# A change to a kernel

A Trainium2 kernel in raw Bass. Each change is traced through the code before it is run; then its result is given, and at the end why.

## The inputs

From the reference program:

~~~python
kernel_name = 'mk_vit_tower_d1_tok_img768_r4_e8acd8'
~~~

The reference program's inputs, by name, type and shape:

~~~text
x: float32 [64, 3, 224, 224]
L0_tok_freq_weight_h: float32 [16]
L0_tok_freq_weight_w: float32 [9]
L0_tok_proj_w: float32 [192, 432]
L0_tok_proj_b: float32 [192]
L0_tok_cls_token: float32 [1, 1, 192]
L0_tok_position_embeddings: float32 [1, 197, 192]
L0_attn_A_re: float32 [192, 64]
L0_attn_A_im: float32 [192, 64]
L0_attn_B_mat: float32 [192, 64]
L0_attn_C_mat: float32 [192, 64]
L0_attn_delta: float32 [192]
L0_ffn_router_w: float32 [192, 8]
L0_ffn_w_gate: float32 [8, 192, 192]
L0_ffn_w_up: float32 [8, 192, 192]
L0_ffn_w_down: float32 [8, 192, 192]
L0_ffn_ws_gate: float32 [192, 768]
L0_ffn_ws_up: float32 [192, 768]
L0_ffn_ws_down: float32 [768, 192]
L0_ffn_sg_w: float32 [192, 1]
L0_ffn_sg_b: float32 [1]
~~~

## The kernel

This version passes the check below. Parts that the changes do not touch are left out, as marked.

~~~python
from contextlib import ExitStack
import numpy as np
import concourse.bass as bass
from concourse import mybir
F32 = mybir.dt.float32
F16 = mybir.dt.float16
U32 = mybir.dt.uint32
ALU = mybir.AluOpType
ACT = mybir.ActivationFunctionType
B, C, IMG, P = 64, 3, 224, 16
SIDE = IMG // P
NPATCH = SIDE * SIDE
HALF = NPATCH // 2
SEQ = NPATCH + 1
D = 192
# ... lines 16 to 19 left out
NST = 64
E, HE, HS = 8, 192, 768
# ... lines 22 to 39 left out
RW = SKIP + 1 + HALF + TC
# ... lines 41 to 43 left out
BT, NT = 512, 4
LAST_NT = 3
NBLK = NTOK // BT + 1
CLASS_TILE = LAST_NT - 1
NSH = HS // 128
# ... lines 49 to 51 left out
W_EXPERT = 4 * HE + 2 * D
W_COLS = W_SHARED + E * W_EXPERT
UNIT = BT
# ... lines 55 to 62 left out
NU = 60
NLATE = 5
NOW = NBLK - NLATE
PACE = [5, 5, 4] * ((NBLK - 1) // 3) + [8]
XR = 8
# ... lines 68 to 74 stand in the diff
        for s in range(P):
            q = ((-r) % P, (-s) % P)
            if q == (r, s):
                selfs.append((r, s))
            elif (r, s) < q:
                pairs.append(((r, s), q))
    first = [p for p, _ in pairs] + selfs[:2]
    second = [q for _, q in pairs] + selfs[:2]
# ... lines 83 to 137 left out
def clear_corners(nc, tile, done):
    for first, last, width in ((32, 64, TC - 32), (64, HALF, TC - 64)):
        nc.vector.memset(tile[first:last, :, :, width:TC], 0.0).then_inc(done, 1)
def load_toeplitz(queue, pairs, tile, n, landed):
    at, step = n * CG * RW, (2 * RW, CG // 2)
    for first, last, width in BANDS:
        queue.dma_start(tile[first:last, :, :, 0:width].rearrange("p q c t w -> p (q c) (t w)"),
                        bass.AP(pairs.tensor, at + 2 * (SKIP + 1 + first),
                                [(2, last - first), step, (1, 2 * width)])).then_inc(landed, 16)
    queue.dma_start(tile[HALF:HALF + 1].rearrange("p q c t w -> p (q c) (t w)"),
                    bass.AP(pairs.tensor, at + 2 * SKIP, [(RW * D, 1), step, (1, 2 * TC)])).then_inc(landed, 16)
def embed(nc, io, outer, u, area, taps, pairs, resid, cls, consts, early_in, corners, row_out, yc, uc, k0, spare, weights):
    with ExitStack() as ctx:
        def sb(name, shape, dt=F32):
            return ctx.enter_context(nc.sbuf_tensor(name, shape, dt))
        def sem(name):
            return outer.enter_context(nc.semaphore(name))
# ... lines 155 to 207 left out
        s = {name: sem(name) for name in names}
        x_in = [sem(f"x_in{i}") for i in range(NSLOT)]
        e_in = [sem(f"e_in{i}") for i in range(2)]
# ... lines 211 to 384 left out
        def tensor(pe):
# ... lines 386 to 395 left out
            def tap_products(g, m):
                half, n = divmod((g - KG) * GI + m, NCG // 2)
                part = slice(half * NST, (half + 1) * NST)
# ... lines 399 to 441 left out
            def step(ins):
                n[0] += 1
                ins.then_inc(s["vector_done"], 1)
                dve.wait_ge(s["vector_done"], n[0])
# ... lines 446 to 627 left out
        return {"sync": sync, "tensor": tensor, "scalar": scalar, "gpsimd": gpsimd, "vector": vector, "sems": s,
                "class_rows": class_rows, "class_products": class_products, "rows_stored": rows_stored}
def mix(nc, outer, embedded, u, area, pairs, early_in, corners, row_out, spare, io, weights):
    with ExitStack() as ctx:
        def sb(name, shape, dt=F32):
            return ctx.enter_context(nc.sbuf_tensor(name, shape, dt))
        def sem(name):
            return outer.enter_context(nc.semaphore(name))
# ... lines 636 to 642 left out
        t_in = [sem(f"t_in{i}") for i in range(NTAP)]
        conv0, conv1, y0, y1 = (sem(n) for n in ("conv0", "conv1", "y0", "y1"))
        u_ready, out_done = embedded["sems"]["u_ready"], embedded["sems"]["out_done"]
        def channel(n, q, c):
            return n // HG * DH + q * DQ + n % HG * CQ + c
        def sync(sp):
            def load(n):
                if n < HG:
                    load_toeplitz(sp, pairs, early[n % NEARLY], n, early_in[n % NEARLY])
                else:
                    load_toeplitz(sp, pairs, t[n % NTAP], n, t_in[n % NTAP])
# ... lines 654 to 666 left out
        def tensor(pe):
            pe.wait_ge(u_ready, NG + 1)
            pe.wait_ge(out_done, 16 * 2)
            for n in range(NCG):
# ... lines 671 to 683 left out
                for bank, done in enumerate((conv0, conv1)):
# ... lines 685 to 695 left out
                    last.then_inc(done, 1)
# ... lines 697 to 727 left out
        def done(queue):
# ... lines 729 to 740 left out
def load_weights(queue, io, weights, n):
    at, width = weight_pieces()[n]
    queue.dma_start(weights["stage"][n % 2][:, 0:width], io["w_all"][:, at:at + width]).then_inc(weights["in"][n % 2], 16)
def load_constants(nc, io, ctx):
    def sb(name, shape, dt=F32):
        return ctx.enter_context(nc.sbuf_tensor(name, shape, dt))
    k = {"w_r": sb("wrf", [128, 2, E + 1]),
# ... lines 748 to 753 left out
         "in": ctx.enter_context(nc.semaphore("const_in"))}
    return k
def feed_forward(nc, io, embedded, mixing, sums, row_out, weights, resid, cls, routed, parts, out, consts):
    with ExitStack() as ctx:
        t = {"w": [ctx.enter_context(nc.sbuf_tensor(f"ffn_w_{n}", [128, W_COLS], F16)) for n in ("hi", "lo")],
             "ident": consts["ident"],
             "units": ctx.enter_context(nc.sbuf_tensor("units", [128, 2, NU], U32)),
             "expert": ctx.enter_context(nc.sbuf_tensor("expert", [128, NU], F32)),
             "pairs": ctx.enter_context(nc.sbuf_tensor("pairs", [128, 1], U32)),
             "xt": [ctx.enter_context(nc.sbuf_tensor(f"xt{i}", [128, 3, BT], F16)) for i in range(XR)],
# ... lines 764 to 770 stand in the diff
        block = ctx.enter_context(nc.Block())
# ... lines 772 to 832 left out
def shared_expert(nc, io, outer, sems, t, mixing, row_out, weights, resid, cls, routed, out, consts):
    with ExitStack() as ctx:
        def sb(name, shape, dt=F32):
            return ctx.enter_context(nc.sbuf_tensor(name, shape, dt))
        def sem(name):
            return outer.enter_context(nc.semaphore(name))
# ... lines 839 to 843 left out
        ones = sb("ones", [128, 128], F16)
# ... lines 845 to 853 left out
        stage = weights["stage"]
# ... lines 855 to 890 left out
        over = stage[0][:, table_at:table_at + E * NBLK].rearrange("p (e b) -> p e b", e=E)
        units = sb("units_of", [128, E])
        table_at += E * NBLK
        starts = stage[0][:, table_at:table_at + (E + 1) * E].rearrange("p (a e) -> p a e", e=E)
        start = sb("start", [128, E + 1])
        jump = sb("jump", [128, E + 1])
        ge, gj = (stage[1][:, i * NU * (E + 1):(i + 1) * NU * (E + 1)].rearrange("p (u e) -> p u e", u=NU)
# ... lines 898 to 904 stand in the diff
        hf = [sb(f"hf{i}", [128, BT]) for i in range(2)]
# ... lines 906 to 911 left out
        px16 = [psx[:, i].bitcast(F16) for i in range(2)]
# ... lines 913 to 923 stand in the diff
        def schedule(body):
            at = 0
            for p, n in enumerate(PACE):
                body(p, at, n)
                at += n
            assert at == NSH * NOW
        def turn(p):
            return 2 if p and PACE[p - 1] == 4 else 1
        def sync(sp):
            def load(b, q):
                n = patch_tiles(b)
                for half in range(2):
                    at = 1 + half * HALF + b * NT
                    sp.dma_start(hin[q][half * B:(half + 1) * B, 0:n],
                                 resid.rearrange("(b l) d -> b l d", l=SEQ)[:, at:at + n]).then_inc(s[f"rows_in{q}"], 16)
# ... lines 939 to 947 left out
            sp.dma_start(t["class"][:], cls[0:1].to_broadcast([128, D])).then_inc(s["class_in"], 16)
            stage_in(2)
            stage_in(3)
            for b in range(NBLK - 2):
                sp.wait_ge(s["h2_ready"], b + 1)
                load(b + 2, b % 2)
                if b + 2 == NBLK - 1:
                    sp.dma_start(hin[b % 2][:, CLASS_TILE], cls[1:2].to_broadcast([128, D])).then_inc(s["class_in"], 16)
# ... lines 956 to 961 left out
            sp.wait_ge(s["units_ready"], 1)
# ... lines 963 to 972 left out
            for q in range(NR):
                sp.wait_ge(s[f"sent{q}"], 32 * sum(tiles(b) for b in range(q, NBLK, NR)))
        def tensor(pe):
            def transposes(b, nt):
                pe.wait_ge(s["xlo_ready"], b + 1)
                for c in range(3):
                    if c == 2 and b:
                        pe.wait_ge(s["ranks_read"], b)
# ... lines 981 to 983 left out
                    if c:
                        last.then_inc(s["xt_ps"], 1)
            def router(b, nt):
                pe.wait_ge(s["xt_0"], b + 1)
                pe.wait_ge(s["xt_a"], b + 1)
# ... lines 989 to 994 left out
                last.then_inc(s["lg_ps"], 1)
# ... lines 996 to 1004 left out
            def up(c):
                b, m = divmod(c, NSH)
                if c >= 2:
                    pe.wait_ge(s["hf_ready"], c - 1)
                for k, (ps, done) in enumerate(((psg, "g_ps"), (psu, "u_ps"))):
# ... lines 1010 to 1014 left out
                    last.then_inc(s[done], 1)
            def down(c):
                b, m = divmod(c, NSH)
                pe.wait_ge(s["hl_ready"], c + 1)
                for t in range(NT):
                    if m == 0 and t % 2 == 0 and b:
                        pe.wait_ge(s["out_ready"], 2 * (b - 1) + t // 2 + 1)
# ... lines 1022 to 1028 left out
                last.then_inc(s["down"], 1)
# ... lines 1030 to 1035 left out
            def body(p, at, n):
                for i in range(n):
                    c = at + i
                    up(c)
                    if i == turn(p):
                        ranks(p)
                    if c == 2:
                        pe.wait_ge(s["stage_lo"], 4)
                    if c >= 2:
                        down(c - 2)
                    if i == 2 and p + 1 < NBLK:
                        transposes(p + 1, tiles(p + 1))
                    if i == 3 and p + 1 < NBLK:
                        router(p + 1, tiles(p + 1))
# ... lines 1050 to 1052 left out
        def scalar(act):
# ... lines 1054 to 1104 left out
            def body(p, at, n):
                r = p + 1
                for i in range(n):
                    c = at + i
                    silu(c)
                    if c:
                        high(c - 1)
                    if i == 0 and r < NBLK:
                        normal(r, tiles(r))
                        x_high(r, tiles(r))
                    if i == 1:
                        tanh(p, tiles(p))
                    if i == 2 and r < NBLK:
                        x_out(r, tiles(r))
                    if i == 3 and staged_at(p):
                        stage_high(staged_at(p))
            schedule(body)
            high(NSH * NOW - 1)
        def gpsimd(pool):
# ... lines 1124 to 1144 left out
            def send(b, t):
                q = b % NR
                if t == 0:
                    pool.wait_ge(s["slots_ready"], b + 1)
                    if b == NBLK - 1:
                        pool.wait_ge(s["near"], 16 * E)
                    if b:
                        pool.wait_ge(s["carried"], b)
                    nc.gpsimd.tensor_tensor(carry[:], eps[:, 0], eps[:, 0], ALU.add).then_inc(s["carried"], 1)
                for k in range(2):
                    nc.gpsimd.indirect_dma_start(
                        out=routed[:, :], out_offset=bass.IndirectOffsetOnAxis(ap=slot[q][:, k, t:t + 1], axis=0),
                        in_=rows_w[q][:, t, :], in_offset=None, bounds_check=XROWS - 1,
                        oob_is_err=False).then_inc(s[f"sent{q}"], 16)
# ... lines 1159 to 1162 left out
            def body(p, at, n):
                a = p + 2
                if p == FILLED:
                    pool.wait_ge(s["stage_lo"], len(pieces))
                    nc.gpsimd.memset(fill.bitcast(F32), 0.0).then_inc(s["fill_ready"], 1)
                send(p, 0)
                send(p, 1)
                if a < NBLK:
                    rstd(a, tiles(a))
                send(p, 2)
                if a < NBLK:
                    x_low(a, tiles(a))
                if tiles(p) == NT:
                    send(p, 3)
            schedule(body)
        def vector(dve):
# ... lines 1179 to 1181 left out
            nc.vector.tensor_tensor(wr[1][:], wrf[:], wr[0][:], ALU.subtract).then_inc(s["wr_ready"], 1)
# ... lines 1183 to 1204 left out
            def step(ins, b, k):
                ins.then_inc(s["route"], 1)
                dve.wait_ge(s["route"], ROUTE * b + k)
            def logits(b, q, nt):
                dve.wait_ge(s["lg_ps"], b + 1)
# ... lines 1210 to 1216 left out
                nc.vector.tensor_tensor(z[:, 0:nt, 0:1], m8[:, 0:nt, 0:1], m8[:, 0:nt, 1:2],
                                        ALU.subtract).then_inc(s["route"], 1)
# ... lines 1219 to 1234 left out
            def read_ranks(b, nt):
# ... lines 1236 to 1239 left out
                nc.vector.tensor_tensor(base[:], base[:], psx[:, 1, 384 + NT * E:384 + (NT + 1) * E],
                                        ALU.add).then_inc(s["ranks_read"], 1)
                if b == NBLK - 2:
                    dve.wait_ge(s["ranks_read"], b + 1)
                    nc.vector.tensor_copy(base_u[:], base[:]).then_inc(s["units_ready"], 1)
            def slots(b, nt):
                q = b % NR
                dve.wait_ge(s["th_ready"], b + 1)
# ... lines 1248 to 1250 left out
                last.then_inc(s["route"], 1)
# ... lines 1252 to 1261 left out
                dve.wait_ge(s["route"], ROUTE * b + 9)
# ... lines 1263 to 1270 left out
                if b >= NR:
                    dve.wait_ge(s[f"sent{q}"], SENT * (b // NR))
                nc.vector.tensor_copy(slot[q][:, :, 0:nt], slotf[:, :, 0:nt]).then_inc(s["slots_ready"], 1)
            def unit_table():
                k = [1]
                def step(ins):
                    k[0] += 1
                    ins.then_inc(s["table"], 1)
                    dve.wait_ge(s["table"], k[0])
# ... lines 1280 to 1291 left out
                step(nc.vector.tensor_tensor(ge[:], const("unit").unsqueeze(2).to_broadcast(shape),
                                             start[:].unsqueeze(1).to_broadcast(shape), ALU.is_ge))
                step(nc.vector.tensor_tensor(gj[:], ge[:], jump[:].unsqueeze(1).to_broadcast(shape), ALU.mult))
                nc.vector.tensor_reduce(t["expert"][:], ge[:], op=ALU.add, axis=X)
                step(nc.vector.tensor_reduce(rowf[:], gj[:], op=ALU.add, axis=X))
                step(nc.vector.tensor_scalar(t["expert"][:], t["expert"][:], 1.0, None, ALU.subtract))
                nc.vector.scalar_tensor_tensor(out=rowf[:], in0=const("unit"), scalar=float(UNIT), in1=rowf[:],
                                               op0=ALU.mult, op1=ALU.add)
                step(nc.vector.tensor_scalar(colf[:], t["expert"][:], float(E - 1), None, ALU.min))
# ... lines 1301 to 1310 stand in the diff
                dve.wait_ge(s["sg_ready"], c + 1)
                dve.wait_ge(s["u_ps"], c + 1)
                if c >= 2:
                    dve.wait_ge(s["hl_ready"], c - 1)
                nc.vector.scalar_tensor_tensor(out=hf[i][:], in0=psu[:, i], scalar=1.0 / SCALE, in1=sg[i][:],
                                               op0=ALU.mult, op1=ALU.mult).then_inc(s["hf_ready"], 1)
            def low(c):
                dve.wait_ge(s["hh_ready"], c + 1)
                nc.vector.tensor_tensor(hl[c % 2][:], hf[c % 2][:], hh[c % 2][:],
                                        ALU.subtract).then_inc(s["hl_ready"], 1)
            def token_out(b):
                dve.wait_ge(s["down"], NSH * (b + 1))
                for i in range(NT):
# ... lines 1324 to 1327 left out
                    if i % 2:
                        last.then_inc(s["out_ready"], 1)
            nc.vector.tensor_copy(base[:], const("cap")).then_inc(s["table"], 1)
            dve.wait_ge(s["table"], 1)
            def stage_low(n):
# ... lines 1333 to 1335 left out
                nc.vector.scalar_tensor_tensor(out=lo, in0=stage[n % 2][:, 0:width], scalar=SCALE, in1=hi,
                                               op0=ALU.mult, op1=ALU.subtract).then_inc(s["stage_lo"], 1)
# ... lines 1338 to 1344 left out
            def body(p, at, n):
                r = p + 1
                for i in range(n):
                    c = at + i
                    hidden(c)
                    if i == turn(p):
                        read_ranks(p, tiles(p))
                    if c:
                        low(c - 1)
                    if c % NSH == 1 and c > NSH:
                        token_out(c // NSH - 1)
                    if i == 0 and p and staged_at(p - 1):
                        stage_low(staged_at(p - 1))
                    if i == 0 and p and PACE[p - 1] == 4:
                        logits(p, p % 2, tiles(p))
                    if i == turn(p):
                        slots(p, tiles(p))
                    if i == n - 2 and r + 1 < NBLK:
                        add(r + 1, (r + 1) % 2, tiles(r + 1))
                    if i == 4 and r < NBLK:
                        logits(r, r % 2, tiles(r))
                    if i == 3 and p == FILLED + 1:
                        dve.wait_ge(s["fill_ready"], 1)
                        nc.vector.tensor_copy(fill[:, :, XW // 2:XW // 2 + 1],
                                              ids[:, NBLK * NT:(NBLK + 1) * NT].unsqueeze(2)
                                              ).then_inc(s["fill_ready"], 1)
                    if i == 3 and r == NBLK:
                        unit_table()
# ... lines 1373 to 1376 left out
def routed_experts(nc, outer, sems, t, weights, routed, parts):
    with ExitStack() as ctx:
        def sb(name, shape, dt=F32):
            return ctx.enter_context(nc.sbuf_tensor("unit_" + name, shape, dt))
# ... lines 1381 to 1384 left out
        gates = [sb(f"gates{i}", [128, NT]) for i in range(RY)]
        span = sb("span", [128, NT])
# ... lines 1387 to 1398 stand in the diff
        y = [sb(f"yu{i}", [128, NT, D]) for i in range(RY)]
# ... lines 1400 to 1402 left out
        ctx.enter_context(nc.psum_tensor("u_unused", [128, 3, 512], F32))
        pso = ctx.enter_context(nc.psum_tensor("u_out", [128, 2, 512], F32))
        names = ("x_in0", "x_in1", "x_in2", "x_in3", "w_in0", "w_in1", "w_in2", "w_in3", "parts_ready", "meta", "g_ps", "u_ps", "c_ps", "sg0_ready",
# ... lines 1406 to 1427 stand in the diff
        def wait(eng, name, value):
            if not (isinstance(value, int) and value <= 0):
# ... lines 1430 to 1437 stand in the diff
                sp.dma_start(words[:, bass.ds(i * NT, NT)],
                             routed[bass.ds(at, UNIT), XW // 2:RX // 2].rearrange("(t p) d -> p t d", p=128)
                             ).then_inc(s[f"w_in{k}"], 16)
            schedule(n, sp, load)
            return n
        def tensor(pe):
            n = pairs(nc.tensor, pe)
            pe.wait_ge(sems["ranks_read"], NBLK)
            def up(i, k, landed):
                col = table(nc.tensor, 1, i)
                pe.wait_ge(s[f"x_in{k}"], landed)
                x = xt[k]
                wait(pe, "h0_ready", i)
                wait(pe, "h1_ready", i)
                pe.wait_ge(sems["ranks_read"], NBLK)
                for k, (ps, done) in enumerate(((psg, "g_ps"), (psu, "u_ps"), (psc, "c_ps"))):
# ... lines 1454 to 1458 left out
                    last.then_inc(s[done], 1)
            def down(i, q):
                col = table(nc.tensor, 1, i)
                wait(pe, "y_d", i)
                wait(pe, "y_a", i)
                pe.wait_ge(s["h0l_ready"], i + 1)
                pe.wait_ge(s["h1l_ready"], i + 1)
                pe.wait_ge(sems["ranks_read"], NBLK)
                prods = ((h0h, 0, 4 * HE), (h0h, 1, 4 * HE), (h0l, 0, 4 * HE), (h1s, 0, 4 * HE + D),
                         (h1s, 1, 4 * HE + D))
                for k in range(NT):
                    o = pso[:, k // 2, (k % 2) * D:(k % 2 + 1) * D]
                    for m, (h, part, off) in enumerate(prods):
                        last = nc.tensor.matmul(o, h[q][:, k * 128:(k + 1) * 128],
# ... lines 1473 to 1479 stand in the diff
                if not (isinstance(i, int) and i == 0):
                    down(i - 1, 1 - q)
            schedule(n, pe, body)
            down(last_unit(n)[0], 1)
            return n
# ... lines 1485 to 1499 stand in the diff
                act.wait_ge(s["c_ps"], i + 1)
                wait(act, "h1_ready", i)
                nc.scalar.activation(sg1[S], psc[0:H1], ACT.Silu, scale=1.0 / SCALE).then_inc(s["sg1_ready"], 1)
                act.wait_ge(s["h0_ready"], i + 1)
                wait(act, "down", i - 1)
                nc.scalar.copy(h0h[q][:], h0[q][:]).then_inc(s["h0h_ready"], 1)
# ... lines 1506 to 1526 stand in the diff
                        out=parts[:, :], out_offset=bass.IndirectOffsetOnAxis(ap=token[r][:, k:k + 1], axis=0),
                        in_=y[r][:, k, :], in_offset=None, bounds_check=2 * NTOK - 1,
                        oob_is_err=False).then_inc(s[f"sent{r}"], 16)
# ... lines 1530 to 1545 stand in the diff
                nc.vector.scalar_tensor_tensor(out=shift[:].unsqueeze(2), in0=first, scalar=expert,
                                               in1=span[:].unsqueeze(2), op0=ALU.is_equal,
                                               op1=ALU.mult).then_inc(s["parts_ready"], 1)
                nc.vector.scalar_tensor_tensor(out=gate1[:].unsqueeze(2), in0=first, scalar=expert,
                                               in1=word[:, :, 2:3].bitcast(F32), op0=ALU.is_equal,
                                               op1=ALU.mult).then_inc(s["parts_ready"], 1)
                dve.wait_ge(s["parts_ready"], 2 * i + 2)
                wait(dve, f"sent{r}", emptied)
                wait(dve, "y_a", i - 1)
# ... lines 1555 to 1562 stand in the diff
                for k in range(2):
                    last = nc.vector.tensor_scalar(y[r][:, k], pso[:, 0, k * D:(k + 1) * D], gates[r][:, k:k + 1], None,
# ... lines 1565 to 1571 stand in the diff
                nc.vector.scalar_tensor_tensor(out=h0[q][:], in0=psu[:], scalar=1.0 / SCALE, in1=sg0[:], op0=ALU.mult,
                                               op1=ALU.mult).then_inc(s["h0_ready"], 1)
                dve.wait_ge(s["sg1_ready"], i + 1)
                nc.vector.scalar_tensor_tensor(out=h1[q][S], in0=psc[S], scalar=1.0 / SCALE, in1=sg1[S],
                                               op0=ALU.mult, op1=ALU.mult).then_inc(s["h1_ready"], 1)
                dve.wait_ge(s["h0h_ready"], i + 1)
                nc.vector.tensor_tensor(h0l[q][:], h0[q][:], h0h[q][:], ALU.subtract).then_inc(s["h0l_ready"], 1)
# ... lines 1579 to 1590 stand in the diff
        def sb(name, shape, dt=F32):
            return ctx.enter_context(nc.sbuf_tensor("end_" + name, shape, dt))
        def sem(name):
            return outer.enter_context(nc.semaphore("e_" + name))
# ... lines 1595 to 1607 stand in the diff
        pso = ctx.enter_context(nc.psum_tensor("end_out", [128, 2, 512], F32))
        y_in = [sem(f"y_in{i}") for i in range(RING)]
# ... lines 1610 to 1616 stand in the diff
            j, m = divmod(c, NSH)
            return NOW + j, m, tiles(NOW + j)
# ... lines 1619 to 1628 stand in the diff
                for k in range(2):
                    at = k * NTOK + b * BT
                    sp.dma_start(y[i][:, k, 0:n], parts[at:at + n * 128].rearrange("(p t) d -> p t d", t=n)
                                 ).then_inc(y_in[i], 16)
                    if b == LAST:
                        at = k * NTOK + CLASS_ROW
                        sp.dma_start(y[i][0:B, k, CLASS_TILE], parts[at:at + B]).then_inc(y_in[i], 16)
# ... lines 1636 to 1643 left out
            for b in range(NBLK):
                if b >= BEHIND:
                    store(b - BEHIND)
                if b >= RING:
                    sp.wait_ge(stored[(b - RING) % BEHIND], 32 * ((b - RING) // BEHIND + 1))
                load(b)
# ... lines 1650 to 1652 left out
                sp.wait_ge(stored[i], 32 * len(range(i, NBLK, BEHIND)) + (16 if i == LAST % BEHIND else 0))
        def tensor(pe, rounds):
# ... lines 1655 to 1661 stand in the diff
                    for a, (wt, x) in enumerate(prods):
                        last = nc.tensor.matmul(ps[:, c % 2, 0:nt * 128], wt[:, k, cols],
                                                xt[b % XR][:, x, 0:nt * 128], start=(a == 0), stop=(a == 4))
# ... lines 1665 to 1677 stand in the diff
                        last = nc.tensor.matmul(o, hx[c % 2][:, k * 128:(k + 1) * 128], wd[i][:, m],
                                                start=(a == 0 and m == 0 and k % 2 == 0),
                                                stop=(a == 2 and m == NSH - 1), skip_group_check=True)
                last.then_inc(down_ps, 1)
            for c in range(CHUNKS + 2):
                if c < CHUNKS:
                    up(c)
                if c >= 2:
                    down(c - 2)
        def scalar(act):
# ... lines 1688 to 1703 stand in the diff
                i, n = b % RING, patch_tiles(b)
                pool.wait_ge(y_in[i], 32 * (b // RING + 1) + (32 if b == LAST else 0))
# ... lines 1706 to 1708 left out
                                        ALU.add).then_inc(pair_added, 1)
# ... lines 1710 to 1728 stand in the diff
                        out=sums, in0=halves(pso[:, i // 2, (i % 2) * D:(i % 2 + 1) * D]),
                        scalar=alpha[b % XR][:, i:i + 1], in1=sums, op0=ALU.mult, op1=ALU.add)
                    if i % 2 or i == tiles(b) - 1:
                        last.then_inc(out_ready, 1)
            def combine(b):
# ... lines 1734 to 1740 stand in the diff
                total = tile_halves(y[i][:, 0, 0:n])
                nc.vector.tensor_tensor(total, block_sums(t, b), total, ALU.add).then_inc(all_added, 1)
            done = 0
# ... lines 1744 to 1757 left out
def build(nc, io, out):
    taps = nc.dram_tensor("taps", (D, RW), F32, kind="Internal").ap()
    pairs = nc.dram_tensor("tap_pairs", (D // 2, RW, 2), F32, kind="Internal").ap()
# ... lines 1761 to 1764 left out
    with ExitStack() as outer:
# ... lines 1766 to 1768 left out
        weights = {"stage": [outer.enter_context(nc.sbuf_tensor(f"stage{i}", [128, W_EXPERT], F32)) for i in range(2)],
                   "in": [outer.enter_context(nc.semaphore(f"stage_in{i}")) for i in range(2)]}
# ... lines 1771 to 1782 left out
def constants():
# ... lines 1784 to 1789 left out
    iota = np.broadcast_to(np.arange(E, dtype=np.float32), (128, NT, E))
    row = np.arange(128)[:, None]
    slot = row * NT + np.arange(NT)[None]
    last = np.concatenate([row * CLASS_TILE + np.arange(CLASS_TILE)[None], CLASS_TILE * 128 + row, 0 * row], 1)
    ids = [b * BT + slot for b in range(NBLK - 1)] + [(NBLK - 1) * BT + last, NOWHERE + 0 * slot]
    return {"fa": fa, "fx": fx, "signs": signs, "iota": np.ascontiguousarray(iota),
            "ids": np.concatenate(ids, 1).astype(np.uint32), "ctab": table_constants(),
# ... lines 1797 to 1803 stand in the diff
        at += width
    return fields, at
def table_constants():
    fields, total = table_fields()
    t = np.zeros((128, total), np.float32)
    valid = np.ones((128, 2, NT), np.float32)
    valid[B:, 1, CLASS_TILE] = 0.0
    far = (1.0 - valid) * XROWS
# ... lines 1812 to 1818 stand in the diff
def layout(inputs):
    g = {k.replace("L0_", ""): np.asarray(v) for k, v in inputs.items()}
    first, second, _, rest = pixel_fold()
    x = g["x"].reshape(B, C, SIDE, P, SIDE, P).transpose(1, 3, 5, 0, 2, 4).reshape(C, P * P, NG, GT)
# ... lines 1823 to 1872 left out
~~~

## The check

Each version is built for the chip and then run in the instruction-level simulator with its race detector on. The run must end, and the outputs must be finite and agree with the reference within bounds. A version can fail by a data race, a semaphore race, a deadlock, NaN or inf, wrong values, a read of memory that it has not written, or a refusal by the build. The simulator fills memory that was never written with NaN and refuses most reads of bytes that still belong to an earlier tile.

## Change 1, to the kernel above

~~~diff
--- before.py
+++ after.py
@@ -68,7 +68,7 @@
 MAX_UNITS = 2 * NTOK // UNIT + E
 MIN_UNITS = -(-2 * NTOK // UNIT)
 STRAIGHT = MIN_UNITS - 2
-RY = 3
+RY, RL = 6, 4
 def pixel_fold():
     pairs, selfs = [], []
     for r in range(P):
@@ -764,7 +764,8 @@
              "alpha": [ctx.enter_context(nc.sbuf_tensor(f"alpha{i}", [128, NT], F32)) for i in range(XR)],
              "sums": sums, "class": ctx.enter_context(nc.sbuf_tensor("class_sums", [128, D], F32))}
         sems = {name: ctx.enter_context(nc.semaphore(name)) for name in
-                ("units_ready", "ranks_read", "out_ready", "sent0", "sent1", "sent2", "r_sent0", "r_sent1", "r_sent2", "r_y_a", "r_y_d", "r_turn")}
+                ("g_ps", "u_ps", "sg_ready", "hf_ready", "hh_ready", "hl_ready", "down",
+                 "units_ready", "ranks_read", "out_ready", "sent0", "sent1", "sent2", *(f"r_sent{i}" for i in range(RY)), "r_y_a", "r_y_d", "r_turn")}
         shared = shared_expert(nc, io, ctx, sems, t, mixing, row_out, weights, resid, cls, routed, out, consts)
         experts = routed_experts(nc, ctx, sems, t, weights, routed, parts)
         end = finish(nc, ctx, sems, t, weights, parts, out)
@@ -898,7 +899,7 @@
                   for i in range(2))
         rowf = sb("rowf", [128, NU])
         colf = sb("colf", [128, NU])
-        pairs2 = sb("pairs2", [128, NU // 2])
+        pairs2 = sb("pairs2", [128, NU // RL])
         pairf = sb("pairf", [128, 1])
         sg = [sb(f"sg{i}", [128, BT]) for i in range(2)]
         hin = [sb(f"hin{i}", [128, NT, D]) for i in range(2)]
@@ -913,11 +914,10 @@
         names = ("class_in", "oh_ready", "rank_ps", "slots_ready", "last_block",
                  "carried", "table", "fill_ready", "fillers", "near", "stage_hi", "stage_lo", "wrf_hi", "wr_ready", "memsets",
                  "rows_in0", "rows_in1", "h2_ready", "stats_ready", "mv_ready", "nm_ready", "ve_ready", "rs_ready", "nb_ready", "xn_ready",
-                 "xhi_ready", "xlo_ready", "xt_ps", "xt_0", "xt_a", "lg_ps", "route", "th_ready",
-                 "g_ps", "u_ps", "sg_ready", "hf_ready",
-                 "hh_ready", "hl_ready", "down")
+                 "xhi_ready", "xlo_ready", "xt_ps", "xt_0", "xt_a", "lg_ps", "route", "th_ready")
         s = {name: sem("b_" + name) for name in names}
-        s.update((name, sems[name]) for name in ("units_ready", "ranks_read", "out_ready", "sent0", "sent1", "sent2"))
+        s.update((name, sems[name]) for name in ("g_ps", "u_ps", "sg_ready", "hf_ready", "hh_ready", "hl_ready", "down",
+                                                 "units_ready", "ranks_read", "out_ready", "sent0", "sent1", "sent2"))
         ROUTE = 10
         FILLED = NBLK - 5
         SENT = 32 * NT
@@ -1301,10 +1301,10 @@
                 step(nc.vector.tensor_scalar(colf[:], colf[:], float(W_EXPERT), float(W_SHARED), ALU.mult, ALU.add))
                 nc.vector.tensor_copy(t["units"][:, 0], rowf[:]).then_inc(s["units_ready"], 1)
                 nc.vector.tensor_copy(t["units"][:, 1], colf[:]).then_inc(s["units_ready"], 1)
-                step(nc.vector.tensor_tensor(pairs2[:], start[:, E:E + 1].to_broadcast([128, NU // 2]),
+                step(nc.vector.tensor_tensor(pairs2[:], start[:, E:E + 1].to_broadcast([128, NU // RL]),
                                              const("even"), ALU.is_gt))
                 step(nc.vector.tensor_reduce(pairf[:], pairs2[:], op=ALU.add, axis=X))
-                step(nc.vector.tensor_scalar(pairf[:], pairf[:], float(STRAIGHT // 2), None, ALU.subtract))
+                step(nc.vector.tensor_scalar(pairf[:], pairf[:], float(STRAIGHT // RL), None, ALU.subtract))
                 nc.vector.tensor_copy(t["pairs"][:], pairf[:]).then_inc(s["units_ready"], 1)
             def hidden(c):
                 i = c % 2
@@ -1387,12 +1387,12 @@
         shift = sb("shift", [128, NT])
         gate1 = sb("gate_part", [128, NT])
         token = [sb(f"token{i}", [128, NT], U32) for i in range(RY)]
-        XB = 4
+        XB = RL
         xt = [sb(f"xtu{i}", [128, 3, UNIT], F16) for i in range(XB)]
         words = sb("words", [128, NU * NT, 4], U32)
         sg0, sg1 = (weights["stage"][0][:, i * UNIT:(i + 1) * UNIT] for i in range(2))
         h0 = [sb(f"h0_{i}", [128, UNIT]) for i in range(2)]
-        h1 = [sb(f"h1_{i}", [128, UNIT]) for i in range(2)]
+        h1 = [weights["stage"][1][:, i * UNIT:(i + 1) * UNIT] for i in range(2)]
         h0h = [sb(f"h0h{i}", [128, UNIT], F16) for i in range(2)]
         h0l = [sb(f"h0l{i}", [128, UNIT], F16) for i in range(2)]
         h1s = [sb(f"h1s{i}", [128, UNIT], F16) for i in range(2)]
@@ -1406,22 +1406,22 @@
                  "sg1_ready", "h0_ready", "h1_ready", "h0h_ready", "h0l_ready", "h1h_ready", "h1l_ready", "down",
                  "const_ready")
         s = {name: outer.enter_context(nc.semaphore("r_" + name)) for name in names}
-        s.update((name, sems["r_" + name]) for name in ("sent0", "sent1", "sent2", "y_a", "y_d", "turn"))
-        def place(i, q):
-            return (i + 2) % RY if isinstance(i, int) else q
+        s.update((name, sems["r_" + name]) for name in (*(f"sent{i}" for i in range(RY)), "y_a", "y_d", "turn"))
+        def place(i):
+            return (i - STRAIGHT + RL) % RY
         def pairs(eng, queue):
             queue.wait_ge(sems["units_ready"], 4)
-            return eng.value_load(t["pairs"][0:1, 0:1], min_val=(MIN_UNITS - STRAIGHT) // 2,
-                                  max_val=(MAX_UNITS + 1 - STRAIGHT) // 2)
+            return eng.value_load(t["pairs"][0:1, 0:1], min_val=-(-(MIN_UNITS - STRAIGHT) // RL),
+                                  max_val=-(-(MAX_UNITS - STRAIGHT) // RL))
         def schedule(n, eng, body):
             for i in range(STRAIGHT):
-                body(i, i % 2, i % XB, 16 * (i // XB + 1), 64 * ((i - 1) // RY))
+                body(i, i % 2, i % XB, 16 * (i // XB + 1), place(i - 1), 64 * ((i - 1) // RY))
             with eng.Fori(0, n) as j:
-                for i in range(2):
-                    body(2 * j + (STRAIGHT + i), i, i, 16 * j + 16 * (STRAIGHT // XB + 1),
-                         64 * j + 64 * ((STRAIGHT - 1) // RY + i))
+                for i in range(RL):
+                    body(RL * j + (STRAIGHT + i), i % 2, i, 16 * j + 16 * (STRAIGHT // XB + 1), (i - 1) % RL,
+                         64 * j + 64 * ((STRAIGHT - 1) // RY + (i > 0)))
         def last_unit(n):
-            return 2 * n + (STRAIGHT - 1), 64 * n + 64 * ((STRAIGHT - 1) // RY)
+            return RL * n + (STRAIGHT - 1), RL - 1, 64 * n + 64 * ((STRAIGHT - 1) // RY)
         def table(eng, row, i):
             lo, hi = ((0, XROWS - UNIT), (W_SHARED, W_SHARED + (E - 1) * W_EXPERT))[row]
             return eng.value_load(t["units"][0:1, row, bass.ds(i, 1)], min_val=lo, max_val=hi)
@@ -1430,8 +1430,8 @@
                 eng.wait_ge(s[name], value)
         def sync(sp):
             n = pairs(nc.sync, sp)
-            def load(i, q, k, landed, emptied):
-                wait(sp, "h1_ready", i - (XB if isinstance(i, int) else 2) + 1)
+            def load(i, q, k, landed, r, emptied):
+                wait(sp, "h1_ready", i - XB + 1)
                 at = table(nc.sync, 0, i)
                 sp.dma_start_transpose(xt[k][:], routed[bass.ds(at, UNIT), 0:XW // 2].bitcast(F16)
                                        ).then_inc(s[f"x_in{k}"], 16)
@@ -1473,7 +1473,7 @@
                                                 w[part][:, bass.ds(col + off, D)],
                                                 start=(m == 0 and k % 2 == 0), stop=(m == 4), skip_group_check=True)
                 last.then_inc(s["down"], 1)
-            def body(i, q, k, landed, emptied):
+            def body(i, q, k, landed, r, emptied):
                 up(i, k, landed)
                 if isinstance(i, int) and i == 0:
                     pe.wait_ge(sems["out_ready"], 2 * NOW)
@@ -1485,15 +1485,14 @@
         def scalar(act):
             n = pairs(nc.scalar, act)
             S = slice(128 - H1, 128)
-            def y_out(i, q, emptied):
-                r = place(i, q)
+            def y_out(i, r, emptied):
                 act.wait_ge(s["down"], i + 1)
                 wait(act, f"sent{r}", emptied)
                 act.wait_ge(s["meta"], i + 1)
                 for k in range(2, NT):
                     last = nc.scalar.mul(y[r][:, k], pso[:, 1, (k - 2) * D:(k - 1) * D], gates[r][:, k:k + 1])
                 last.then_inc(s["y_a"], 1)
-            def body(i, q, k, landed, emptied):
+            def body(i, q, k, landed, r, emptied):
                 act.wait_ge(s["g_ps"], i + 1)
                 wait(act, "h0_ready", i)
                 nc.scalar.activation(sg0[:], psg[:], ACT.Silu, scale=1.0 / SCALE).then_inc(s["sg0_ready"], 1)
@@ -1506,21 +1505,20 @@
                 act.wait_ge(s["h1_ready"], i + 1)
                 nc.scalar.copy(h1s[q][S], h1[q][S]).then_inc(s["h1h_ready"], 1)
                 if not (isinstance(i, int) and i == 0):
-                    y_out(i - 1, 1 - q, emptied)
+                    y_out(i - 1, r, emptied)
             schedule(n, act, body)
-            unit, emptied = last_unit(n)
-            y_out(unit, 1, emptied)
+            unit, r, emptied = last_unit(n)
+            y_out(unit, r, emptied)
         def gpsimd(pool):
             n = pairs(nc.gpsimd, pool)
-            def send(i, q, turn):
-                r = place(i, q)
+            def send(i, r, turn):
                 pool.wait_ge(s["meta"], i + 1)
                 pool.wait_ge(s["y_a"], i + 1)
                 pool.wait_ge(s["y_d"], i + 1)
                 if not isinstance(i, int):
                     pool.wait_ge(s["turn"], turn)
                 if not isinstance(i, int) or i == STRAIGHT - 2:
-                    done = 32 if not isinstance(i, int) else 64 * (STRAIGHT // RY) - 32
+                    done = 64 // RL if not isinstance(i, int) else 64 * (STRAIGHT // RY) - 64 // RL
                     nc.gpsimd.tensor_tensor(carry[:], const[:], const[:], ALU.add).then_inc(s["turn"], done)
                 for k in range(NT):
                     nc.gpsimd.indirect_dma_start(
@@ -1530,16 +1528,16 @@
             nc.gpsimd.memset(const[:], 0.0).then_inc(s["const_ready"], 1)
             nc.gpsimd.memset(span[:], float(NTOK)).then_inc(s["const_ready"], 1)
             pool.wait_ge(s["const_ready"], 2)
-            def body(i, q, k, landed, emptied):
+            def body(i, q, k, landed, r, emptied):
                 if not (isinstance(i, int) and i == 0):
-                    send(i - 1, 1 - q, emptied + 32 * (1 - q))
+                    send(i - 1, r, emptied + 64 * (k == 0) + 64 // RL * (k - 1))
             schedule(n, pool, body)
-            send(last_unit(n)[0], 1, last_unit(n)[1] + 32)
+            unit, r, emptied = last_unit(n)
+            send(unit, r, emptied + 64 - 64 // RL)
         def vector(dve):
             n = pairs(nc.vector, dve)
             S = slice(128 - H1, 128)
-            def meta(i, q, emptied):
-                r = place(i, q)
+            def meta(i, r, emptied):
                 word = words[:, bass.ds(i * NT, NT)]
                 first = word[:, :, 1:2].bitcast(F32)
                 expert = t["expert"][:, bass.ds(i, 1)]
@@ -1555,8 +1553,7 @@
                 nc.vector.tensor_tensor(token[r][:].unsqueeze(2), shift[:].unsqueeze(2), word[:, :, 0:1], ALU.add)
                 nc.vector.tensor_tensor(gates[r][:].unsqueeze(2), gate1[:].unsqueeze(2), word[:, :, 3:4].bitcast(F32),
                                         ALU.add).then_inc(s["meta"], 1)
-            def y_out(i, q, emptied):
-                r = place(i, q)
+            def y_out(i, r, emptied):
                 dve.wait_ge(s["down"], i + 1)
                 wait(dve, f"sent{r}", emptied)
                 dve.wait_ge(s["meta"], i + 1)
@@ -1565,7 +1562,7 @@
                                                    ALU.mult)
                 last.then_inc(s["y_d"], 1)
             dve.wait_ge(s["const_ready"], 2)
-            def body(i, q, k, landed, emptied):
+            def body(i, q, k, landed, r, emptied):
                 dve.wait_ge(s[f"w_in{k}"], landed)
                 dve.wait_ge(s["sg0_ready"], i + 1)
                 dve.wait_ge(s["u_ps"], i + 1)
@@ -1579,12 +1576,12 @@
                 dve.wait_ge(s["h1h_ready"], i + 1)
                 nc.vector.tensor_tensor(h1s[q][0:H1], h1[q][S], h1s[q][S], ALU.subtract).then_inc(s["h1l_ready"], 1)
                 if not (isinstance(i, int) and i == 0):
-                    meta(i - 1, 1 - q, emptied)
-                    y_out(i - 1, 1 - q, emptied)
+                    meta(i - 1, r, emptied)
+                    y_out(i - 1, r, emptied)
             schedule(n, dve, body)
-            unit, emptied = last_unit(n)
-            meta(unit, 1, emptied)
-            y_out(unit, 1, emptied)
+            unit, r, emptied = last_unit(n)
+            meta(unit, r, emptied)
+            y_out(unit, r, emptied)
         return {"sync": sync, "tensor": tensor, "scalar": scalar, "gpsimd": gpsimd, "vector": vector}
 def finish(nc, outer, sems, t, weights, parts, out):
     with ExitStack() as ctx:
@@ -1595,13 +1592,13 @@
         RING, BEHIND = 5, 3
         wa, wb, wd = shared_weights(t)
         xt, alpha = t["xt"], t["alpha"]
-        y = [sb(f"part{i}", [128, 2, NT, D]) for i in range(RING - 1)]
-        sb("gap", [128, 40])
+        y = [sb(f"part{i}", [128, 2, NT, D]) for i in range(3)]
+        sb("gap", [128, 584])
         sg = [weights["stage"][0][:, i * BT:(i + 1) * BT] for i in range(2)]
         hf = [weights["stage"][1][:, i * BT:(i + 1) * BT] for i in range(2)]
         hh = [sb(f"hh{i}", [128, BT], F16) for i in range(2)]
         hl = [sb(f"hl{i}", [128, BT], F16) for i in range(2)]
-        y.append(sb(f"part{RING - 1}", [128, 2, NT, D]))
+        y += [sb(f"part{i}", [128, 2, NT, D]) for i in range(3, RING)]
         psg = ctx.enter_context(nc.psum_tensor("end_gate", [128, 2, 512], F32))
         psu = ctx.enter_context(nc.psum_tensor("end_up", [128, 2, 512], F32))
         ctx.enter_context(nc.psum_tensor("end_unused", [128, 2, 512], F32))
@@ -1610,7 +1607,8 @@
         stored = [sem(f"stored{i}") for i in range(BEHIND)]
         pair_added, all_added = sem("pair_added"), sem("all_added")
         g_ps, u_ps, sg_ready, hf_ready, hh_ready, hl_ready, down_ps, out_ready = (
-            sem(n) for n in ("g_ps", "u_ps", "sg_ready", "hf_ready", "hh_ready", "hl_ready", "down_ps", "out_ready"))
+            sems[n] for n in ("g_ps", "u_ps", "sg_ready", "hf_ready", "hh_ready", "hl_ready", "down", "out_ready"))
+        DONE = NSH * NOW
         CHUNKS = NSH * NLATE
         FIRST_COMBINED = 6
         def place(c):
@@ -1619,10 +1617,11 @@
         LAST = NBLK - 1
         CLASS_ROW = LAST * BT + CLASS_TILE * 128
         def sync(sp, rounds):
-            for q in range(2):
+            for q in range(RL):
                 sp.wait_ge(sems[f"r_sent{q}"], 64 * rounds + 64 * (STRAIGHT // RY))
             sp.wait_ge(sems["r_turn"], 64 * rounds + 64 * (STRAIGHT // RY))
-            sp.wait_ge(sems["r_sent2"], 64 * (STRAIGHT // RY))
+            for q in range(RL, RY):
+                sp.wait_ge(sems[f"r_sent{q}"], 64 * (STRAIGHT // RY))
             images = out[0:NTOK].rearrange("(b l) d -> b l d", l=SEQ)
             def load(b):
                 i, n = b % RING, patch_tiles(b)
@@ -1655,7 +1654,7 @@
             def up(c):
                 b, m, nt = place(c)
                 if c >= 2:
-                    pe.wait_ge(hf_ready, c - 1)
+                    pe.wait_ge(hf_ready, DONE + c - 1)
                 for k, (ps, done) in enumerate(((psg, g_ps), (psu, u_ps))):
                     cols = slice(m * 128, (m + 1) * 128)
                     prods = ((wa[0], 0), (wa[1], 0), (wa[0], 2), (wb[0], 1), (wb[1], 1))
@@ -1665,13 +1664,13 @@
                     last.then_inc(done, 1)
             def down(c):
                 b, m, nt = place(c)
-                pe.wait_ge(hl_ready, c + 1)
+                pe.wait_ge(hl_ready, DONE + c + 1)
                 if c == 0:
-                    pe.wait_ge(sems["r_y_d"], 2 * rounds + STRAIGHT)
-                    pe.wait_ge(sems["r_y_a"], 2 * rounds + STRAIGHT)
+                    pe.wait_ge(sems["r_y_d"], RL * rounds + STRAIGHT)
+                    pe.wait_ge(sems["r_y_a"], RL * rounds + STRAIGHT)
                 for k in range(nt):
                     if m == 0 and k % 2 == 0 and c:
-                        pe.wait_ge(out_ready, 2 * (b - NOW - 1) + k // 2 + 1)
+                        pe.wait_ge(out_ready, 2 * (b - 1) + k // 2 + 1)
                     o = pso[:, k // 2, (k % 2) * D:(k % 2 + 1) * D]
                     prods = ((hh, 0), (hh, 1), (hl, 0))
                     for a, (hx, i) in enumerate(prods):
@@ -1688,16 +1687,16 @@
             for c in range(CHUNKS + 1):
                 if c < CHUNKS:
                     n = place(c)[2] * 128
-                    act.wait_ge(g_ps, c + 1)
+                    act.wait_ge(g_ps, DONE + c + 1)
                     if c >= 2:
-                        act.wait_ge(hf_ready, c - 1)
+                        act.wait_ge(hf_ready, DONE + c - 1)
                     nc.scalar.activation(sg[c % 2][:, 0:n], psg[:, c % 2, 0:n], ACT.Silu,
                                          scale=1.0 / SCALE).then_inc(sg_ready, 1)
                 if c >= 1:
                     n = place(c - 1)[2] * 128
-                    act.wait_ge(hf_ready, c)
+                    act.wait_ge(hf_ready, DONE + c)
                     if c >= 3:
-                        act.wait_ge(down_ps, c - 2)
+                        act.wait_ge(down_ps, DONE + c - 2)
                     nc.scalar.copy(hh[(c - 1) % 2][:, 0:n], hf[(c - 1) % 2][:, 0:n]).then_inc(hh_ready, 1)
         def gpsimd(pool):
             for b in range(NBLK):
@@ -1710,19 +1709,19 @@
         def vector(dve):
             def hidden(c):
                 i, n = c % 2, place(c)[2] * 128
-                dve.wait_ge(sg_ready, c + 1)
-                dve.wait_ge(u_ps, c + 1)
+                dve.wait_ge(sg_ready, DONE + c + 1)
+                dve.wait_ge(u_ps, DONE + c + 1)
                 if c >= 2:
-                    dve.wait_ge(hl_ready, c - 1)
+                    dve.wait_ge(hl_ready, DONE + c - 1)
                 nc.vector.scalar_tensor_tensor(out=hf[i][:, 0:n], in0=psu[:, i, 0:n], scalar=1.0 / SCALE,
                                                in1=sg[i][:, 0:n], op0=ALU.mult, op1=ALU.mult).then_inc(hf_ready, 1)
             def low(c):
                 i, n = c % 2, place(c)[2] * 128
-                dve.wait_ge(hh_ready, c + 1)
+                dve.wait_ge(hh_ready, DONE + c + 1)
                 nc.vector.tensor_tensor(hl[i][:, 0:n], hf[i][:, 0:n], hh[i][:, 0:n],
                                         ALU.subtract).then_inc(hl_ready, 1)
             def token_out(b):
-                dve.wait_ge(down_ps, NSH * (b - NOW + 1))
+                dve.wait_ge(down_ps, NSH * (b + 1))
                 for i in range(tiles(b)):
                     sums = tile_sums(t, b, i)
                     last = nc.vector.scalar_tensor_tensor(
@@ -1734,7 +1733,7 @@
                 i = b % RING
                 dve.wait_ge(pair_added, b + 1)
                 if b >= NOW:
-                    dve.wait_ge(out_ready, 2 * (b - NOW + 1))
+                    dve.wait_ge(out_ready, 2 * (b + 1))
                 n = patch_tiles(b)
                 if b == LAST:
                     nc.vector.tensor_tensor(y[i][0:B, 0, n], t["class"][0:B], y[i][0:B, 0, n], ALU.add)
@@ -1797,7 +1796,7 @@
             "ident": np.eye(128, dtype=np.float16), "tri": np.triu(np.ones((128, 128)), 1).astype(np.float16)}
 def table_fields():
     widths = (("valid", 2 * NT), ("far", 2 * NT), ("cap", E), ("starts", E + 1), ("thr", NBLK), ("unit", NU),
-              ("below", (E + 1) * E), ("even", NU // 2))
+              ("below", (E + 1) * E), ("even", NU // RL))
     fields, at = {}, 0
     for name, width in widths:
         fields[name] = (at, width)
@@ -1812,7 +1811,7 @@
     valid[:, 1, LAST_NT:] = 0.0
     values = {"valid": valid.reshape(128, -1), "far": far.reshape(128, -1), "cap": np.arange(E) * CAP,
               "starts": np.r_[0, np.full(E, CAP)], "thr": np.arange(NBLK) * UNIT, "unit": np.arange(NU),
-              "below": np.tril(np.ones((E + 1, E)), -1).reshape(-1), "even": 2 * np.arange(NU // 2)}
+              "below": np.tril(np.ones((E + 1, E)), -1).reshape(-1), "even": RL * np.arange(NU // RL)}
     for name, (at, width) in fields.items():
         t[:, at:at + width] = values[name]
     return t
~~~

### Trace

1. Diff in order.
 - `RY, RL = 6, 4`: ring of y/gates/token 3 to 6, loop unroll 2 to 4.
 - `sems`: g_ps, u_ps, sg_ready, hf_ready, hh_ready, hl_ready, down shared between shared expert and finish; r_sent0..5.
 - `pairs2`, `pairf`, "even": thirty columns become fifteen, step 4.
 - `XB = RL`: still 4. `h1` becomes views of `weights["stage"][1]`.
 - `place`, `pairs`, `schedule`, `last_unit`: new slot and count arithmetic.
 - `load`: one h1_ready threshold. `send`: turn increments 16.
 - finish: parts 0-2, gap 584, hh/hl, parts 3-4; semaphores offset by `DONE`; waits on six sent semaphores.

2. Constants. NTOK = 64*197 = 12608, so NBLK = 25, NOW = 20, NSH = 6, DONE = 120. PACE sums to 14*8+8 = 120. MIN_UNITS = ceil(25216/512) = 50, MAX_UNITS = 49+8 = 57, STRAIGHT = 48. 48 divides by 6, 4 and 2.

3. Trip count. `pairs2` counts start[E] > 0, 4, ..., 56, which is ceil(total/4). Total 50 gives 13, 57 gives 15; less 48//4 = 12 leaves 1 to 3. `value_load` bounds are ceil(2/4) = 1 and ceil(9/4) = 3. They agree. The highest unit is 48+12-1 = 59, inside NU = 60, and `words` has NU*NT columns.

4. Slots. `place(u)` = (u-44)%6: unit 0 at 4, 1 at 5, 2 at 0, 5 at 3, 47 at 3. The loop uses (i-1)%4: unit 47 at 3, 48 at 0, 49 at 1, 50 at 2, 51 at 3. Does the boundary match? At i=0, j=0 the slot is 3, the same as place(47). The loop then uses 0..3 only.

5. Emptied counts. One send adds 4*16 = 64. Straight unit u passes 64*(u//6): unit 6 on slot 4 waits 64 after unit 0's send. Unit 47 in the loop: 64*(47//6+0) = 448, and slot 3 had units 5..41, seven uses. Unit 48: 64*8 = 512, and slot 0 had 2, 8, ..., 44, eight uses. Unit 51 at j=1: 64+448 = 512, eight uses including 47. The last unit 4n+47 waits 64n+448, which is 7+n uses. The waits take full counts with one unit in flight per semaphore, so the Trainium skill's warning under "DMA: Bandwidth & Descriptors" about mixed partial completions is met.

6. Turn. Unit 46 adds 64*8-16 = 496. Loop k=0 waits 64j+448+64-16 = 64j+496, then adds 16, reaching 512. k=1 waits 512, k=2 waits 528, k=3 waits 544, reaching 560. j=1, k=0 waits 560. The final send waits 64n+496, and the total 64n+512 is what finish waits for. The `carry` writes on consecutive Pool instructions are therefore ordered.

7. Loads. `wait(sp, "h1_ready", i - XB + 1)` for unit 48 asks for 45, meaning unit 44 is done, whose three products read xt[0]. Unit 51 asks for 48, meaning unit 47, slot 3. x_in{k} had 12 landings per slot, and the 13th gives 16*13, matching `16 * j + 16 * (STRAIGHT // XB + 1)`. The q parity: loop q = i%2, `down(i - 1, 1 - q)`, and the last unit has i=3, so `down(..., 1)` is right. The vector h0 and h1 waits keep their form.

8. h1 in stage[1]. W_EXPERT = 1152 floats against 1024 needed. Other users: ge and gj, 2*60*9 = 1080 floats, read only by vector inside `unit_table`, with later `step` waits before it ends; the first h1 write is by vector much later. Does `fill` lie there? The line is left out; ge and gj already leave just 72 floats of stage[1] free of themselves, and the weight pieces are finished before `FILLED`. Finish's hf uses the same bytes: ACT's `copy(h1s...)` is awaited by vector through `h1h_ready`, and vector's own h1 read is behind `h1l_ready`, which PE awaits before the `down` that vector's `y_out` awaits, so hf(0) is later than every h1 read. No pair remains unordered among the printed accesses.

9. Shared semaphores. Shared expert adds 1 per chunk to each of g_ps, u_ps, hf_ready, hl_ready and down, and its final `token_out(19)` needs down at 120. PE waits `out_ready` for 40 before its first routed down. In finish, `up(2)` waits hf_ready 121; `down(0)` waits hl_ready 121; ACT chunk 3 waits down 121, freeing hh[0]; `token_out(20)` waits 126 = 120+6; `down` for b=21 waits out_ready 2*20+1 = 41, block 20's first increment; combine waits 42. The last block with 3 tiles still adds twice. The tuple order matches the names. The same engine increments each semaphore in both phases. The semaphore count falls by eight and rises by three.

10. y_d and y_a waits: `RL * rounds + STRAIGHT` is exactly the number of units. sent0..3 reach 64n+512, sent4 and sent5 reach 512. All agree with step 5.

11. Finish layout. Parts 0-2 end at 18432, the gap ends at 20768, hh and hl cover 20768-24864, parts 3-4 end at 37152. With small routed tensors of A bytes first, h0 ends at A+20224, h0h/h0l/h1s end at A+26368, and y runs to A+44800. Can ACT's hh write hit y while a send reads it? No for any A at or above 0, since 24864 < A+26368. It may meet h0, h0h or h0l; ACT's final `y_out` waits `down` of the last unit, which PE reaches after h0l_ready and h1l_ready. hl by vector is also after its own `down` wait. Parts over y are loaded only after all six sent waits. Those close.

12. Space. Routed grows by 9216 for y, loses 4096 for h1, and gains about 96 to 192 for gates and tokens. Whether the shared expert's scope is already larger lies in lines left out, so no total can be formed. Likewise, early DMA loads to xt and words start 100 to 200 bytes higher, and the shared `sg` moved down about 60; that margin cannot be seen.

13. Extra units. With pairs at most one surplus unit ran; now up to three (total 53 gives n=2, 56 units). Their expert is 8, the column is clipped by `min E-1`, and the row is expected past the last expert's region with strides of 512, as `rowf` has no clip printed. They need rows up to XROWS-UNIT and filler words of NOWHERE. CAP, XROWS and the filler stores are left out. If only one unit were filled, never-written DRAM would be read; NU = 60, unchanged by the diff, already provides table entries for three. This stays open.

14. Weighing. Every slot, count and alias with printed lines agrees. The riskiest new access among printed ones is y/token reuse across the straight-loop boundary, closed by `64 * ((STRAIGHT - 1) // RY + (i > 0))`. The residual risks are the surplus units' rows (G) and space (H), neither shown by a printed line. The forecast is a pass.

Verdict before the run: it passes the check (chance of passing: 68 in 100).

### Result

The version passed the check.

## Why change 1 passed

A near version failed with a data race:

~~~text
RaceCondition: Single-core race (core 0)
WRITE(end_hl0) without proper synchronization with prior op READ(unit_yu0) that updates r_sent0 to 528, but this WRITE only waited on r_sent0 >= 512. The prior op is SDMA packets on SWDGE queue 0 (qPoolDynamic) engines 0,1,2,3,4,5,6,7,8,9,10,11,12,13,14,15 (#390 on engine 0).
Prior Instruction I-18869 :  PL DMACopy out=[dt.float32@parts_set:[[192, 25216], [1, 192]]] in=[dt.float32@unit_yu0_set:[[768, 128], [1, 192]], dt.uint32@unit_token0_set:[[4, 128], [1, 1]], R[Pool_val_25215_18867]] queue=qPoolDynamic mode=Copy oob_is_err=False cce_op=AluOpType.bypass single_packet=False ant_dge_precooked=False  update:S[r_sent0]+=16
[cut]
~~~

From that version to this one (the hunks that bear on the fault; 4 others are left out):

~~~diff
--- before.py
+++ after.py
@@ -1593,11 +1593,11 @@
         wa, wb, wd = shared_weights(t)
         xt, alpha = t["xt"], t["alpha"]
-        y = [sb(f"part{i}", [128, 2, NT, D]) for i in range(RING - 1)]
-        sb("gap", [128, 40])
+        y = [sb(f"part{i}", [128, 2, NT, D]) for i in range(3)]
+        sb("gap", [128, 584])
         sg = [weights["stage"][0][:, i * BT:(i + 1) * BT] for i in range(2)]
         hf = [weights["stage"][1][:, i * BT:(i + 1) * BT] for i in range(2)]
         hh = [sb(f"hh{i}", [128, BT], F16) for i in range(2)]
         hl = [sb(f"hl{i}", [128, BT], F16) for i in range(2)]
-        y.append(sb(f"part{RING - 1}", [128, 2, NT, D]))
+        y += [sb(f"part{i}", [128, 2, NT, D]) for i in range(3, RING)]
         psg = ctx.enter_context(nc.psum_tensor("end_gate", [128, 2, 512], F32))
         psu = ctx.enter_context(nc.psum_tensor("end_up", [128, 2, 512], F32))
~~~

The place where it could most easily break is the scratch that `finish` lays over the routed phase's `y` ring. `hh` and `hl` are written without a wait on any `r_sent`. Only `sync` waits for the sends, before its part loads.

A part is 6144 bytes. Here three parts and `sb("gap", [128, 584])` put `hh` and `hl` at 20768 to 24864 from the shared base. With A bytes of small routed tensors first, `y[0]` starts at A+26368, so they cannot meet. Parts 3 and 4 do cover `y`, but their loads follow the waits on all six sent semaphores.

The near version had four parts and `sb("gap", [128, 40])`. `end_hl0` then stood at 26784 to 27808, which overlaps `unit_yu0` (A+26368 to A+29440) for A below 1440. The message names that pair. The send's first DMA takes `r_sent0` to 528, and the write had waited only for 512, the slot's emptied count before unit 48. `down` says that the products are in PSUM, and `y_d` and `y_a` say that `y` was computed; none says that its DMA has read it.

The rule, from the message and the code: before an engine writes bytes that a DMA still reads, it needs proof that the DMA has completed, here its completion count. The DMA page likewise ties completion to the full semaphore increment.

On a chip. No chip run of this version is shown, and a pass in the simulator leaves that open.

The trace in hindsight. Step 11 decided it: it set `hl`'s end, 24864, against A+26368 and gave the part loads to the sent waits. Step 14 ranked slot reuse in the ring as riskiest, while the near failure lay in the layout of step 11. Steps 3 to 7, 9 and 10 recount correctly, among them turn 64n+512, down 126 and `out_ready` 41. Steps 12 and 13 rested on left-out lines, and the 100 to 200 bytes in step 12 is a guess, since the unpadded growth is 96. The pass settles for the checker that the build has space and that these inputs raised no fault in the surplus units' rows. Other routings are not run.

To carry over. When a ring that DMAs read grows and a later phase reuses its space, add up both layouts in bytes. For each overlapping buffer, check that its own writer waits for those DMAs' full counts, because a wait on the sync queue covers only what that queue issues or releases.
